# A change to a kernel

A Trainium2 kernel in raw Bass. Each change is traced through the code before it is run; then its result is given, and at the end why.

## The inputs

From the reference program:

~~~python
kernel_name = 'mk_gnn_preln_d4_gnn_r16_18b6f2'
~~~

The reference program's inputs, by name, type and shape:

~~~text
x: float32 [3125, 128]
src: int32 [100000]
dst: int32 [100000]
edge_attr_16: float32 [100000, 16]
edge_type_8: int32 [100000]
edge_weight: float32 [100000]
L0_gnn_W: float32 [128, 128]
L0_gnn_att_src: float32 [8, 16]
L0_gnn_att_dst: float32 [8, 16]
L0_gnn_bias: float32 [128]
L0_gnn_gamma: float32 [128]
L0_gnn_beta: float32 [128]
L1_gnn_comp1: float32 [8, 8]
L1_gnn_V1: float32 [8, 128, 128]
L1_gnn_bias1: float32 [128]
L1_gnn_comp2: float32 [8, 8]
L1_gnn_V2: float32 [8, 128, 128]
L1_gnn_bias2: float32 [128]
L2_gnn_Wq: float32 [128, 512]
L2_gnn_bq: float32 [512]
L2_gnn_Wk: float32 [128, 512]
L2_gnn_bk: float32 [512]
L2_gnn_Wv: float32 [128, 512]
L2_gnn_bv: float32 [512]
L2_gnn_Wskip: float32 [128, 128]
L2_gnn_bskip: float32 [128]
L2_gnn_Wbeta: float32 [384]
L2_gnn_gn_weight: float32 [128]
L2_gnn_gn_bias: float32 [128]
L2_gnn_gn_mean_scale: float32 [128]
L3_gnn_ee_w1: float32 [16, 128]
L3_gnn_ee_b1: float32 [128]
L3_gnn_ee_g1: float32 [128]
L3_gnn_ee_bb1: float32 [128]
L3_gnn_ee_w2: float32 [128, 128]
L3_gnn_ee_b2: float32 [128]
L3_gnn_mlp_w1: float32 [128, 128]
L3_gnn_mlp_b1: float32 [128]
L3_gnn_mlp_g1: float32 [128]
L3_gnn_mlp_bb1: float32 [128]
L3_gnn_mlp_w2: float32 [128, 128]
L3_gnn_mlp_b2: float32 [128]
L3_gnn_mlp_g2: float32 [128]
L3_gnn_mlp_bb2: float32 [128]
~~~

## The kernel

This version passes the check below. Parts that the changes do not touch are left out, as marked.

~~~python
from contextlib import ExitStack
import concourse.bass as bass
from concourse import mybir
F32 = mybir.dt.float32
I32 = mybir.dt.int32
ALU = mybir.AluOpType
ACT = mybir.ActivationFunctionType
AX_X = mybir.AxisListType.X
P = 128
N = 3125
E = 100000
D = 128
# ... lines 13 to 18 left out
K = 2 * SS
SETS = K // 8
NQ = 4
JB = 104
assert ST + NT - 1 <= SS and SS == 4 * JB and SETS % NQ == 0
# ... lines 24 to 29 left out
def build(nc, t, out):
    ctx = ExitStack()
    with ctx:
# ... lines 33 to 35 left out
        def sem(name):
            stage_sems.append(nc.alloc_semaphore(name=name))
            return stage_sems[-1]
# ... lines 39 to 62 left out
        PS = ctx.enter_context(nc.psum_tensor("PS", [P, 4096], F32))
# ... lines 64 to 71 left out
        spill0 = dram("spill0", [SETS, P, 8 * 136])
        spill2 = dram("spill2", [SETS, P, 8 * 129])
# ... lines 74 to 77 left out
        attr_slots = dram("attr_slots", [SETS, 8, 16, P])
# ... lines 79 to 89 left out
        def load_tiles(eng, row, at, top):
            _, values = nc.values_load_multi_w_load_instructions(row[0:1, bass.ds(at, 4)], engines=[eng], min_val=0, max_val=top,
# ... lines 92 to 104 left out
        def stage_setup():
            s_x, s_row, s_zero = sem("s_x"), sem("s_row"), sem("s_zero")
# ... lines 107 to 123 left out
            with nc.Block() as block:
                @block.sync
                def _(sp):
                    sp.dma_start(last_i, t["dst"][:, SUPER - 1:SUPER].rearrange("s o -> o s"),
                                 allow_slow_non_contiguous=True).then_inc(s_row, 16)
                    sp.wait_ge(s_zero, 1)
# ... lines 130 to 166 left out
                def _(dve):
                    ch = Chain("c_setup", dve)
                    dve.memset(X[:, (NT - 1) * D:NW], 0.0).then_inc(s_zero, 1)
# ... lines 170 to 175 left out
                    dve.wait_ge(s_row, 16)
# ... lines 177 to 286 left out
        def project_tiles(pe, srcT, w, s_out, s_in=None):
            for g in range(7):
                if s_in is not None:
# ... lines 290 to 301 left out
        def gather_sets(pool, name, table, idx, G, width, idx_now, full, frees):
            row = table.shape[1]
# ... lines 304 to 306 left out
            def two_rounds(i, last):
                for r in range(2):
                    for q in range(NQ):
# ... lines 310 to 321 left out
                        for k in range(8 * q, 8 * q + 8):
                            pool.indirect_dma_start(
                                out=G[:, k * width:k * width + row], out_offset=None, in_=table,
# ... lines 325 to 327 left out
            rounds = SETS // NQ
# ... lines 329 to 332 left out
        def each_set(eng, step, between=()):
            at = 0
            for part in tuple(between) + (None,):
                with eng.Fori(at, at + 2 if part else SETS // NQ - 1) as i:
# ... lines 337 to 341 left out
            i = SETS // NQ - 1
            for q in range(NQ):
                step(i, q, i * NQ + q, NQ - 1 - q)
        def after(i, q, n=1):
            return i + (q + n) // NQ, (q + n) % NQ, i * NQ + (q + n)
        def stage_scores(name, heads, table, width, node_tab, node_w, spill, aside=None):
# ... lines 348 to 365 left out
            with nc.Block() as block:
# ... lines 367 to 398 left out
                def _(sp):
# ... lines 400 to 418 left out
                    for q in range(NQ):
                        sp.wait_ge(spilled[q], 16 * (SETS // NQ) + 16)
# ... lines 421 to 635 left out
        def stage_aggregate(name, acc, chunks, heads=0, spill=None, width=D, table=None, idx=None,
                            edge_w=None):
            W = sum(chunks)
# ... lines 639 to 644 left out
            Y = [A[:, o + 8 * W * i:o + 8 * W * (i + 1)] for i in range(2)] if heads or edge_w is not None else None
            o += 16 * W if Y else 0
            if edge_w is not None:
# ... lines 648 to 652 left out
            RG = 4 if len(chunks) == 2 or edge_w is not None else 8
            full = [sem(f"{name}_g{q}") for q in range(NQ)]
            attr_full = [sem(f"{name}_at{q}") for q in range(NQ)]
            m_done, y_done, sum_done, add_done, z_done, r_done = (sem(name + x) for x in
# ... lines 657 to 662 left out
            with nc.Block() as block:
                @block.sync
                def _(sp):
                    if spill is not None:
                        with sp.Fori(0, SETS // NQ) as i:
# ... lines 668 to 674 left out
                    if edge_w is not None:
                        sp.wait_ge(s_ones, 1)
                        with sp.Fori(0, SETS // NQ) as i:
# ... lines 678 to 683 left out
                if heads:
                    @block.gpsimd
                    def _(pool):
                        pool.sem_inc(y_done, CR)
                        with pool.Fori(0, SETS // NQ) as i:
# ... lines 689 to 708 left out
                if table is not None:
                    @block.gpsimd
                    def _(pool):
                        gather_sets(pool, name, table, idx, G, width, idx_now, full,
                                    [(sum_done, 4) if edge_w is None else (r_done, 1)])
                @block.scalar
                def _(act):
                    if heads == 4:
                        act.sem_inc(ya_done, CR)
                        with act.Fori(0, SETS // NQ) as i:
# ... lines 719 to 731 left out
                    if edge_w is not None:
                        act.sem_inc(r_done, CR)
                        with act.Fori(0, SETS // NQ) as i:
                            for q in range(NQ):
# ... lines 736 to 749 left out
                                ins.then_inc(r_done, 1)
                @block.tensor
                def _(pe):
                    pe.sem_inc(sum_done, CR)
                    if edge_w is not None:
                        pe.sem_inc(z_done, CR)
                    def features(i, q, s):
                        pe.wait_ge(attr_full[q], i * 16 + 16)
                        pe.wait_ge(r_done, s + (1 - 2 + CR))
# ... lines 759 to 763 left out
                    def step(i, q, s, more):
                        if edge_w is not None:
                            if more:
                                features(*after(i, q))
                            pe.wait_ge(r_done, s + 1 + CR)
                        elif table is not None:
# ... lines 770 to 775 left out
                        for u in range(4):
                            ss = s * 4 + u
                            pe.wait_ge(add_done, ss * 2 + (2 - 2 * RG + CR))
                            for c, wc in enumerate(chunks):
                                b, at = region(q * 4 + u, c), sum(chunks[:c])
# ... lines 781 to 787 left out
                    if edge_w is not None:
# ... lines 789 to 792 left out
                def _(dve):
                    ch = Chain(name + "_c0", dve)
                    ch(dve.memset(ACC, 0.0))
                    if edge_w is not None:
# ... lines 797 to 800 left out
                    dve.sem_inc(add_done, CR)
                    def prepare(i, q, s, load=lambda: None):
                        dve.wait_ge(sum_done, s * 4 + (4 - 8 + CR))
                        if heads:
                            nc.vector.tensor_tensor(v3(M[q % 2]), bc_mid(iota_row[:], 8),
                                                    bc_in(drel[:, bass.ds(s * 8, 8)], P), ALU.is_equal
                                                    ).then_inc(m_done, 1)
                        else:
                            nc.vector.tensor_scalar(dcol[:, 8 * q:8 * q + 8], drel[:, bass.ds(s * 8, 8)], 1.0, None,
                                                    ALU.mult).then_inc(s_v, 1)
                            dve.wait_ge(s_v, s + 1)
                            for k in range(8):
                                c = 8 * q + k
                                ins = nc.vector.tensor_scalar(M[q % 2][:, k * P:(k + 1) * P], iota_row[:],
                                                              dcol[:, c:c + 1], None, ALU.is_equal)
                            ins.then_inc(m_done, 1)
                        tiles = load()
                        return tiles
                    def add_up(q, s, tiles):
                        for u, n in enumerate(tiles):
                            ss = s * 4 + u
                            dve.wait_ge(sum_done, ss + 1 + CR)
                            if heads == 8:
                                dve.wait_ge(add_done, ss * 2 + CR)
                                a = ACC[:, bass.ds(n * W, W)]
                                b = region(q * 4 + u, 0)
                                nc.vector.tensor_tensor(a, a, PS[:, b:b + W], ALU.add).then_inc(add_done, 2)
                                continue
                            for v in range(2):
                                dve.wait_ge(add_done, ss * 2 + (v - 1 + CR))
                                lo, hi = ((0, W // 2), (W // 2, W))[v]
                                b = region(q * 4 + u, v if lead == 2 else 0) + (0 if lead == 2 else lo)
                                a = ACC[:, bass.ds(n * W + lo, hi - lo)]
                                nc.vector.tensor_tensor(a, a, PS[:, b:b + hi - lo], ALU.add).then_inc(add_done, 1)
                    def tiles_of(s):
                        return load_tiles(mybir.EngineType.DVE, ntile, s * 4, NT - 1)
                    def step(i, q, s, more):
                        if more:
                            tiles = prepare(*after(i, q), lambda: tiles_of(s))
                        else:
                            tiles = tiles_of(s)
                        add_up(q, s, tiles)
                    prepare(0, 0, 0)
                    each_set(dve, step)
            return ACC
        def stage_gat(ad, aside):
            LAG, RG = 8, 16
            CH = SETS // 4
            DEN = 3200
            B7 = PS[:, 3584:4096]
            G = A[:, 256:256 + RG * 1088]
            o = 256 + RG * 1088
            DB = [A[:, o + 1024 * i:o + 1024 * (i + 1)] for i in range(2)]
            MT = [A[:, o + 2048 + 1024 * i:o + 3072 + 1024 * i] for i in range(2)]
            M = [A[:, o + 4096 + 1024 * i:o + 5120 + 1024 * i] for i in range(2)]
            assert o + 6144 <= 24576
            Y = [att[:, 1024 * i:1024 * (i + 1)] for i in range(2)]
            E = [att[:, 2048 + 256 * i:2304 + 256 * i] for i in range(2)]
            EX = [att[:, 2560 + 256 * i:2816 + 256 * i] for i in range(2)]
            XS, SC, DX = (att[:, 3072 + 256 * i:3328 + 256 * i] for i in range(3))
            RST = att[:, 3840:4097]
            KEY = [att[:, 4104 + 128 * i:4232 + 128 * i] for i in range(2)]
            FM, LM = att[:, 4360:4488], att[:, 4488:4616]
            pq, f8 = att[:, 4616:4620], att[:, 4624:4632]
            e1 = [att[:, 4640 + 64 * i:4704 + 64 * i] for i in range(2)]
            zeros = att[:, 4768:5280]
            o = 5280
            T33, L33, R33 = (att[0:2, o + 136 * i:o + 136 * i + 132] for i in range(3))
            o += 408
            F32_, LB, RB, PV, QV = (att[0:2, o + 128 * i:o + 128 * (i + 1)] for i in range(5))
            o += 640
            OH, BD = att[0:2, o:o + 128], att[0:2, o + 128:o + 136]
            mx, dd, fx = (att[0:2, o + 136 + 4 * i:o + 140 + 4 * i] for i in range(3))
            delta = att[0:2, o + 148:o + 150]
            r0 = att[0:2, o + 152:o + 152 + CH]
            assert o + 200 <= 6656
            kf, kl, cont = (HT[0:2, K * i:K * (i + 1)] for i in range(3))
            link, back = A[0:2, 28800:28800 + K], A[0:2, 29632:29632 + K]
            full = [sem(f"f_g{q}") for q in range(RG)]
            s_db = [sem(f"f_db{q}") for q in range(2)]
# ... lines 881 to 889 stand in the diff
                return kf[:, 32 * c:32 * c + 1]
            def step_of(s):
                return (s // 4 - 1, s % 4) if 4 <= s < SETS + 4 else (None, None)
            with nc.Block() as block:
                @block.sync
                def _(sp):
                    def load_dst(s):
                        sp.dma_start(DB[s % 2], rows[0:1, s * 1024:(s + 1) * 1024].to_broadcast([P, 1024])
                                     ).then_inc(s_db[s % 2], 16)
                    def load_key(c):
                        for h in range(4):
                            sp.dma_start(KEY[c % 2][32 * h:32 * h + 32, :], slots[32 * c:32 * c + 32, :]
                                         ).then_inc(s_kd[c % 2], 16)
                    load_dst(0)
                    load_dst(1)
                    sp.dma_start(kf, slots[:, 0:1].rearrange("c o -> o c").to_broadcast([2, K]),
                                 allow_slow_non_contiguous=True).then_inc(s_row, 16)
                    sp.dma_start(kl, slots[:, P - 1:P].rearrange("c o -> o c").to_broadcast([2, K]),
                                 allow_slow_non_contiguous=True).then_inc(s_row, 16)
                    sp.dma_start(r0, drel_rows.rearrange("(c j) e -> c (j e)", j=16)[:, 0:1].rearrange("c o -> o c")
                                 .to_broadcast([2, CH]), allow_slow_non_contiguous=True).then_inc(s_row, 16)
                    load_key(0)
                    load_key(1)
                    aside.loads(sp)
                    for s in range(2, SETS):
                        sp.wait_ge(mt_done, s - 1)
                        load_dst(s)
                        if s % 4 == 3 and 2 <= s // 4 < CH:
                            sp.wait_ge(d_done, s // 4 - 1)
                            load_key(s // 4)
                    aside.stores(sp)
                @block.gpsimd
                def _(pool):
                    for s in range(SETS):
                        if s >= RG:
                            pool.wait_ge(y_done, s - RG + 1)
                        for k in range(8):
                            o = ((s % RG) * 8 + k) * 136
                            pool.indirect_dma_start(
                                out=G[:, o:o + 136], out_offset=None, in_=tab0,
                                in_offset=bass.IndirectOffsetOnAxis(ap=idx_src[:, 8 * s + k:8 * s + k + 1], axis=0)
                            ).then_inc(full[s % RG], 16)
                @block.scalar
                def _(act):
                    def onehots(s):
                        act.wait_ge(s_db[s % 2], 16 * (s // 2 + 1))
                        if s >= 2:
                            act.wait_ge(mm_done, s - 1)
                        nc.scalar.activation(MT[s % 2], DB[s % 2], ACT.Abs, bias=pidx[:, 0:1], scale=-1.0
                                             ).then_inc(s_ab, 1)
                        act.wait_ge(s_ab, s + 1)
                        nc.scalar.activation(MT[s % 2], MT[s % 2], ACT.Relu, bias=ones[:, 0:1], scale=-1.0
                                             ).then_inc(mt_done, 1)
                    onehots(0)
                    for s in range(SETS + 4):
                        if s + 1 < SETS:
                            onehots(s + 1)
                        c, b = step_of(s)
                        if b == 0:
                            act.wait_ge(t1_done, c + 1)
                            if c:
                                act.wait_ge(d_done, c)
                            nc.scalar.copy(XS, B7[:, 128:384]).then_inc(x_done, 1)
                        elif b == 2:
                            act.wait_ge(d_ready, c + 1)
                            nc.scalar.activation(fx, dd, ACT.Exp, scale=flag(c)).then_inc(fx_done, 1)
                        elif b == 3:
                            act.wait_ge(t4_done, c + 1)
                            if c >= 2:
                                act.wait_ge(sum_done, 4 * (c - 1))
                                act.wait_ge(y_done, 4 * (c - 1))
                            nc.scalar.activation(EX[c % 2], B7[:, 128:384], ACT.Exp).then_inc(ex_done, 1)
                @block.vector
                def _(dve):
                    ch = Chain("f_c", dve)
                    relation = aside.vector(dve)
                    dve.memset(zeros, 0.0).then_inc(s_zero, 1)
                    def flags():
                        dve.wait_ge(s_row, 48)
                        ch(dve.memset(cont[:, 0:1], -BIG))
# ... lines 970 to 992 left out
                        ch(dve.tensor_scalar(r, r, -BIG, None, ALU.mult))
                        dve.sem_inc(mask_done, 1)
                    def scans(c):
                        dve.wait_ge(x_done, c + 1)
                        ch(dve.tensor_tensor_scan(SC, RST[:, 0:256], XS, -BIG, ALU.add, ALU.max))
                        dve.tensor_tensor_scan(SC[:, ::-1], RST[:, 1:257][:, ::-1], SC[:, ::-1], -BIG, ALU.add, ALU.max
                                               ).then_inc(f_done, 1)
                    def chain(c):
                        sl = slice(32 * c, 32 * c + 32)
                        t3, r3, l3 = (a.rearrange("p (h j) -> p h j", j=33) for a in (T33, R33, L33))
                        f3, b3, rb3, p3, q3 = (a.rearrange("p (h j) -> p h j", j=32) for a in (F32_, LB, RB, PV, QV))
                        dve.tensor_copy(t3[:, :, 0:1], r3[:, :, 32:33])
                        dve.tensor_copy(l3[:, :, 1:33], bc_mid(link[:, sl], 4))
                        dve.tensor_copy(b3, bc_mid(back[:, sl], 4))
                        dve.tensor_scalar(OH, iota_row[0:2, :], r0[:, c:c + 1], None, ALU.is_equal)
                        dve.wait_ge(t2_done, c + 1)
                        dve.tensor_copy(t3[:, :, 1:33], B7[0:2, 256:384].rearrange("p (h j) -> p h j", j=32))
                        ch(dve.tensor_copy(F32_, B7[0:2, 128:256]))
                        dve.sem_inc(r_done, 1)
                        dve.tensor_tensor_scan(R33, L33, T33, -BIG, ALU.add, ALU.max)
                        ch(dve.tensor_tensor_scan(RB[:, ::-1], LB[:, ::-1], F32_[:, ::-1], -BIG, ALU.add, ALU.max))
                        ch(dve.tensor_tensor(p3, r3[:, :, 0:32], bc_mid(cont[:, sl], 4), ALU.add))
                        dve.tensor_tensor(q3[:, :, 0:31], rb3[:, :, 1:32], bc_mid(cont[:, 32 * c + 1:32 * c + 32], 4),
                                          ALU.add)
                        ch(dve.tensor_tensor(mx, rb3[:, :, 0], p3[:, :, 0], ALU.max))
                        dve.tensor_tensor(dd, t3[:, :, 0], mx, ALU.subtract).then_inc(d_ready, 1)
                        dve.wait_ge(fx_done, c + 1)
                        dve.scalar_tensor_tensor(BD.rearrange("p (g h) -> p g h", g=2), bc_mid(fx, 2), -1.0,
                                                 bc_in(delta, 4), ALU.add, ALU.mult).then_inc(pq_ready, 1)
                    def maxima(c):
                        dve.wait_ge(t3_done, c + 1)
                        dve.tensor_copy(f8, B7[:, 136:144])
                        ch(dve.tensor_copy(pq, B7[:, 128:132]))
                        dve.sem_inc(p_done, 1)
                        g = [SC[:, 128 * i:128 * (i + 1)] for i in range(2)]
                        dve.scalar_tensor_tensor(g[0], FM, pq[:, 0:1], g[0], ALU.add, ALU.max)
                        ch(dve.scalar_tensor_tensor(g[1], FM, pq[:, 1:2], g[1], ALU.add, ALU.max))
                        dve.scalar_tensor_tensor(g[0], LM, pq[:, 2:3], g[0], ALU.add, ALU.max)
                        ch(dve.scalar_tensor_tensor(g[1], LM, pq[:, 3:4], g[1], ALU.add, ALU.max))
                        if c:
                            dve.wait_ge(t4_done, c)
                        dve.tensor_tensor(DX, XS, SC, ALU.subtract).then_inc(d_done, 1)
                    def rescale(c):
                        n = dve.value_load(ntile[0:1, 16 * c:16 * c + 1], min_val=0, max_val=NT - 1)
                        dve.wait_ge(sum_done, 4 * c)
                        a = PS[:, bass.ds(n * D, D)].rearrange("p (h c) -> p h c", c=16)
                        d = PS[:, bass.ds(n * 8 + DEN, 8)]
                        dve.scalar_tensor_tensor(d, f8, 1.0, d, ALU.add, ALU.mult)
                        ch(dve.scalar_tensor_tensor(a, bc_in(f8, 16), 1.0, a, ALU.add, ALU.mult))
                        dve.sem_inc(scale_done, 1)
                    def weigh(s):
                        if s >= 2:
                            dve.wait_ge(sum_done, s - 1)
                        dve.tensor_tensor(v3(M[s % 2]), bc_mid(iota_row[:], 8), bc_in(drel[:, 8 * s:8 * s + 8], P),
                                          ALU.is_equal).then_inc(m_done, 1)
                        c, q = s // 4, s % 4
                        dve.wait_ge(ex_done, c + 1)
                        dve.wait_ge(full[s % RG], 128 * (s // RG + 1))
                        w = EX[c % 2].rearrange("p (h j) -> p j h", j=32)[:, 8 * q:8 * q + 8, :]
                        g = G[:, (s % RG) * 1088:(s % RG + 1) * 1088].rearrange("p (k f) -> p k f", f=136)
                        dve.tensor_tensor(Y[s % 2].rearrange("p (k h c) -> p k h c", k=8, h=8),
                                          g[:, :, 0:D].rearrange("p k (h c) -> p k h c", h=8), bc_in(w, 16), ALU.mult
                                          ).then_inc(y_done, 1)
                    def scores(s):
                        c, q = s // 4, s % 4
                        if c >= 2:
                            dve.wait_ge(t1_done, c - 1)
                        dve.wait_ge(full[s % RG], 128 * (s // RG + 1))
                        dve.wait_ge(mm_done, s + 1)
                        g = G[:, (s % RG) * 1088:(s % RG + 1) * 1088].rearrange("p (k f) -> p k f", f=136)
                        e3 = e1[s % 2].rearrange("p (k h) -> p k h", h=8)
                        if s >= 2:
                            dve.wait_ge(e_done, s - 1)
                        dve.tensor_tensor(e3, B7[:, 0:64].rearrange("p (k h) -> p k h", h=8), g[:, :, D:D + 8], ALU.add
                                          ).then_inc(read_done, 1)
                        dve.wait_ge(read_done, s + 1)
                        dve.scalar_tensor_tensor(
                            E[c % 2].rearrange("p (h j) -> p j h", j=32)[:, 8 * q:8 * q + 8, :], e3, 0.2, e3,
                            ALU.mult, ALU.max).then_inc(e_done, 1)
                    for s in range(SETS + LAG):
# ... lines 1073 to 1084 stand in the diff
                            relation[s // 20 - 1]()
                @block.tensor
                def _(pe):
                    pe.wait_ge(s_zero, 1)
                    for b in range(7):
                        nc.tensor.matmul(PS[:, b * 512:(b + 1) * 512], ident[:], zeros, start=True, stop=True)
                    def score_products(s):
                        tiles = load_tiles(mybir.EngineType.PE, ntile, s * 4, NT - 1)
                        pe.wait_ge(mt_done, s + 1)
                        c, b = step_of(s - 1)
                        if b is not None:
                            pe.wait_ge((x_done, r_done, p_done, ex_done)[b], c + 1)
                        elif s:
                            pe.wait_ge(read_done, s)
                        for k in range(8):
                            ins = nc.tensor.matmul(B7[:, k * 8:k * 8 + 8], MT[s % 2][:, k * P:(k + 1) * P],
                                                   ad[:, bass.ds(tiles[k // 2] * 8, 8)], start=True, stop=True)
                        ins.then_inc(mm_done, 1)
                    def softmax_step(s):
# ... lines 1104 to 1111 stand in the diff
                                ins = nc.tensor.transpose(B7[:, 128 + 128 * g:256 + 128 * g],
                                                          E[c % 2][:, 128 * g:128 * (g + 1)], ident[:])
                            ins.then_inc(t1_done, 1)
                        elif b == 1:
                            pe.wait_ge(f_done, c + 1)
                            s3 = SC.rearrange("p (g e) -> p g e", g=2)
                            nc.tensor.transpose(B7[0:2, 128:256], s3[:, :, 0], ident[:])
                            nc.tensor.transpose(B7[0:2, 256:384], s3[:, :, P - 1], ident[:]).then_inc(t2_done, 1)
                        elif b == 2:
                            pe.wait_ge(pq_ready, c + 1)
                            nc.tensor.transpose(B7[:, 128:130], PV, ident[0:2, 0:2])
                            nc.tensor.transpose(B7[:, 130:132], QV, ident[0:2, 0:2])
                            nc.tensor.matmul(B7[:, 136:144], OH, BD, start=True, stop=True).then_inc(t3_done, 1)
                        else:
                            pe.wait_ge(d_done, c + 1)
                            for g in range(2):
                                ins = nc.tensor.transpose(B7[:, 128 + 128 * g:256 + 128 * g],
                                                          DX[:, 128 * g:128 * (g + 1)], ident[:])
                            ins.then_inc(t4_done, 1)
                    def sums(s, tiles, half):
                        c, q = s // 4, s % 4
                        for k in range(4 * half, 4 * half + 4):
                            n, m = tiles[k // 2], M[s % 2][:, k * P:(k + 1) * P]
                            w = EX[c % 2].rearrange("p (h j) -> p j h", j=32)[:, 8 * q + k, :]
                            nc.tensor.matmul(PS[:, bass.ds(n * D, D)], m, Y[s % 2][:, k * P:(k + 1) * P],
                                             start=False, stop=True, skip_group_check=True)
                            ins = nc.tensor.matmul(PS[:, bass.ds(n * 8 + DEN, 8)], m, w,
                                                   start=False, stop=True, skip_group_check=True)
                        if half:
                            ins.then_inc(sum_done, 1)
# ... lines 1142 to 1153 stand in the diff
        def stage_sum(name, table, rel, aside=None):
            RG, RM, GROUPS_N = 16, 4, -(-ST // 4)
            G = A[:, 0:RG * 1024]
            M = [att[:, 1024 * i:1024 * (i + 1)] for i in range(RM)]
            src, typ = HT[:, 0:2 * ST].bitcast(I32), HT[:, 2 * ST:4 * ST].bitcast(I32)
            pos = HT[0:1, 2368:2368 + SS].bitcast(I32)
            zeros = A[:, 30208:30720]
            full = [sem(f"{name}_g{q}") for q in range(RG)]
            s_ix, s_rows, s_pos = sem(name + "_ix"), sem(name + "_rows"), sem(name + "_pos")
            m_done, sum_done, s_zero = sem(name + "_m"), sem(name + "_s"), sem(name + "_z")
            with nc.Block() as block:
                @block.sync
                def _(sp):
                    sp.dma_start(src, t["src_t"]).then_inc(s_ix, 16)
                    if rel:
                        sp.dma_start(typ, t["etype_t"]).then_inc(s_ix, 16)
                    if aside:
                        aside.loads(sp)
                        aside.slots(sp)
                        aside.stores(sp)
                if aside:
                    @block.scalar
                    def _(act):
                        aside.scalar(act)
                @block.gpsimd
                def _(pool):
                    pool.wait_ge(s_rows, 1)
                    for g in range(GROUPS_N):
                        if g >= RG:
                            pool.wait_ge(sum_done, g - RG + 7)
                        for c in range(8 * g, min(8 * g + 8, 2 * ST)):
                            o = (c % (8 * RG)) * D
                            pool.indirect_dma_start(
                                out=G[:, o:o + D], out_offset=None, in_=table,
                                in_offset=bass.IndirectOffsetOnAxis(ap=src[:, c:c + 1], axis=0)
                            ).then_inc(full[g % RG], 16)
                @block.vector
                def _(dve):
                    parts = aside.vector(dve) if aside else {}
                    if rel:
                        dve.wait_ge(s_ix, 32)
                        dve.scalar_tensor_tensor(src, src, float(R_REL), typ, ALU.mult, ALU.add).then_inc(s_rows, 1)
                    else:
                        dve.wait_ge(s_ix, 16)
                        dve.sem_inc(s_rows, 1)
                    dve.tensor_scalar(pos, estep[:], 4 * RG - 1, None, ALU.bitwise_and).then_inc(s_pos, 1)
                    dve.memset(zeros, 0.0).then_inc(s_zero, 1)
                    for s in range(SETS):
                        if s in parts:
                            parts[s]()
                        m = M[s % RM]
                        if s >= RM:
                            dve.wait_ge(sum_done, s - RM + 1)
                        if rel:
                            for k in range(8):
                                c = s * 8 + k
                                ins = dve.tensor_scalar(m[:, k * P:(k + 1) * P], iota_row[:], drel[:, c:c + 1],
                                                        wgt[:, c:c + 1], ALU.is_equal, ALU.mult)
                        else:
                            ins = dve.tensor_tensor(v3(m), bc_mid(iota_row[:], 8), bc_in(drel[:, s * 8:s * 8 + 8], P),
                                                    ALU.is_equal)
                        ins.then_inc(m_done, 1)
                @block.tensor
                def _(pe):
                    parts = aside.tensor(pe) if aside else {}
                    pe.wait_ge(s_zero, 1)
                    for b in range(7):
                        nc.tensor.matmul(PS[:, b * 512:(b + 1) * 512], ident[:], zeros, start=True, stop=True)
                    pe.wait_ge(s_pos, 1)
                    for s in range(SETS):
                        if s in parts:
                            parts[s]()
                        tiles = load_tiles(mybir.EngineType.PE, ntile, s * 4, NT - 1)
                        at = load_tiles(mybir.EngineType.PE, pos, s * 4, 4 * RG - 1)
                        pe.wait_ge(m_done, s + 1)
                        if s < GROUPS_N:
                            pe.wait_ge(full[s % RG], 128 * (s // RG) + 16 * min(8, 2 * ST - 8 * s))
                        for u, (n, e) in enumerate(zip(tiles, at)):
                            acc = PS[:, bass.ds(n * D, D)]
                            for g in range(2):
# ... lines 1234 to 1239 left out
        def bn_vector(dve, ch, Z, gamma, beta, v, mean_scale=None, by_group=None):
# ... lines 1241 to 1244 left out
            if mean_scale is not None:
# ... lines 1246 to 1256 left out
            if by_group is None:
# ... lines 1258 to 1262 left out
        def bn_sems(name):
            return tuple(sem(f"{name}_bn{x}") for x in ("z", "cen", "sq", "sum", "var", "std"))
# ... lines 1265 to 1707 left out
        class EdgeStatistics:
            def __init__(self):
                (self.s_ld, self.s_m, self.s_cen, self.s_gm, self.s_g, self.s_r, self.s_rc, self.s_t, self.s_tw, self.s_v,
                 self.s_var, self.s_std, self.s_row, self.s_row2, self.s_sl) = (
                    sem("e_" + x) for x in ("ld", "m", "cen", "gm", "g", "r", "rc", "t", "tw", "v", "var", "std",
                                            "row", "row2", "sl"))
# ... lines 1714 to 1720 left out
                self.row = B[0:1, o + 1024:o + 1152]
# ... lines 1722 to 1731 left out
            def slots(self, sp):
                with sp.Fori(0, SETS) as s:
# ... lines 1734 to 1737 left out
            def stores(self, sp):
                sp.wait_ge(self.s_sl, 16 * 4 * SETS)
                sp.wait_ge(self.s_row, 1)
                sp.dma_start(small[16:17, 0:D], self.row).then_inc(self.s_row2, 16)
# ... lines 1742 to 1770 left out
            def vector(self, dve):
                ch = Chain("e_c", dve)
                mean, std, row, cov = self.mean, self.std, self.row, self.cov
# ... lines 1774 to 1793 left out
                def fold():
# ... lines 1795 to 1808 left out
                    ch(dve.tensor_tensor(row, PS[0:1, 3584:3584 + D], self.b1[0:1, :], ALU.add))
                    ch(dve.tensor_tensor(row, self.b1[0:1, :], row, ALU.subtract))
                    ch(dve.tensor_tensor(row, row, std[0:1, :], ALU.mult))
                    dve.tensor_tensor(row, row, self.bb1[0:1, :], ALU.add).then_inc(self.s_row, 1)
# ... lines 1813 to 1948 left out
~~~

## The check

Each version is built for the chip and then run in the instruction-level simulator with its race detector on. The run must end, and the outputs must be finite and agree with the reference within bounds. A version can fail by a data race, a semaphore race, a deadlock, NaN or inf, wrong values, a read of memory that it has not written, or a refusal by the build. The simulator fills memory that was never written with NaN and refuses most reads of bytes that still belong to an earlier tile.

## Change 1, to the kernel above

~~~diff
--- before.py
+++ after.py
@@ -881,9 +881,9 @@
             s_kd = [sem(f"f_kd{q}") for q in range(2)]
             (mt_done, s_ab, mm_done, read_done, e_done, t1_done, x_done, mask_done, f_done, t2_done, r_done, d_ready,
              fx_done, pq_ready, t3_done, p_done, d_done, t4_done, ex_done, scale_done, m_done, y_done, sum_done,
-             s_zero, s_row, s_lk) = (sem("f_" + x) for x in (
+             s_zero, s_row) = (sem("f_" + x) for x in (
                  "mt", "ab", "mm", "rd", "e", "t1", "x", "mask", "f", "t2", "r", "dr", "fx", "pr", "t3", "p", "d", "t4",
-                 "ex", "sc", "m", "y", "sum", "z", "row", "lk"))
+                 "ex", "sc", "m", "y", "sum", "z", "row"))
             rows = drel_rows.rearrange("j e -> (j e)").unsqueeze(0)
             slots = key_rows.rearrange("j (g e) -> (j g) e", g=2)
             def flag(c):
@@ -1073,12 +1073,12 @@
                         if s == 3:
                             flags()
                         c, b = step_of(s)
-                        if s >= LAG and s % 4 == 0:
-                            rescale((s - LAG) // 4)
                         if b is not None:
                             (masks, scans, chain, maxima)[b](c)
                         if s >= LAG:
                             weigh(s - LAG)
+                        if s >= LAG and s % 4 == 0:
+                            rescale((s - LAG) // 4)
                         if s < SETS:
                             scores(s)
                         if s in (20, 40, 60, 80):
@@ -1104,8 +1104,8 @@
                         c, b = step_of(s)
                         if s < SETS:
                             pe.wait_ge(read_done, s + 1)
-                        elif b:
-                            pe.wait_ge((x_done, r_done, p_done)[b - 1], c + 1)
+                        else:
+                            pe.wait_ge((ex_done, x_done, r_done, p_done)[b], c + 1 if b else c)
                         if b == 0:
                             pe.wait_ge(e_done, 4 * c + 4)
                             for g in range(2):
@@ -1142,12 +1142,14 @@
                     for s in range(SETS + LAG):
                         if s < SETS:
                             score_products(s)
+                        if s >= SETS and step_of(s)[1] is not None:
+                            softmax_step(s)
                         if s >= LAG:
                             tiles = load_tiles(mybir.EngineType.PE, ntile, (s - LAG) * 4, NT - 1)
                             pe.wait_ge(scale_done, (s - LAG) // 4 + 1)
                             pe.wait_ge(y_done, s - LAG + 1)
                             sums(s - LAG, tiles, 0)
-                        if step_of(s)[1] is not None:
+                        if s < SETS and step_of(s)[1] is not None:
                             softmax_step(s)
                         if s >= LAG:
                             sums(s - LAG, tiles, 1)
~~~

### Trace

1. Hunks, in order.
   - Hunk 1 drops `s_lk` and its name string `"lk"` from the semaphore tuple of `stage_gat`.
   - Hunk 2 moves DVE `rescale` (PS banks 0-6, `f8`, `scale_done`) behind the masks/scans/chain/maxima call and behind `weigh` (M, Y, `m_done`, `y_done`).
   - Hunk 3 gives the tail of `softmax_step` a wait for b == 0: `ex_done` at c.
   - Hunk 4 runs `softmax_step` before `sums(...,0)` when s >= SETS, which changes bank 7 traffic.

2. Tuple lengths. The old names are 25 before `s_lk` and 26 with it. The new strings are "mt" to "t4" (18), then ex, sc, m, y, sum, z, row (7): 25. The names are 18 up to `t4_done`, then `ex_done, scale_done, m_done, y_done, sum_done, s_zero, s_row` (7): 25. No printed line uses `s_lk`. Lines 970 to 992 are left out, so a use there cannot be excluded.

3. Sizes: SS = 416, K = 832, SETS = 104, LAG = 8. `step_of` gives c = 25, b = 0..3 at s = 104..107.

4. Can `weigh(4c)` run before `rescale(c)` without losing a guard? At s = 8, `weigh(0)` fills M[0] and Y[0] with no earlier reader. At s = 12, `weigh(4)` waits `sum_done` 3, so sums(2), the last reader of M[0] and Y[0], is complete. Set 3 may still run, but it reads index 1. The wait of 4 in `rescale(1)` was stronger than needed here. EX comes under `ex_done` c+1 and G under `full`.

5. Can PE add before the rescaling? `pe.wait_ge(scale_done, (s - LAG) // 4 + 1)` stands in front of every sums call, beside the `y_done` wait. `rescale(c)` itself waits `sum_done` 4c, so sets up to 4c-1 are in and 4c is blocked until `scale_done`. Banks 0-6 have one user at a time. Meanwhile PE writes only B7, columns 3584 and up, while DEN + 8n ends at 3400 in bank 6.

6. Is `f8` still the right chunk? `maxima(c)` writes it at s = 4c+7 and `ch` on the following copy closes it. `rescale(c)` reads it at 4c+8, and the next write is at 4c+11. The call now ahead of it is `masks(c+1)`. Its body is left out, but `masks(0)` at s = 4 already runs with no rescale before it.

7. Could the later rescale make a cycle? At s = 12 DVE needs `ex_done` 2 for `weigh(4)`. ACT at s = 11 waits `t4_done` 2, which PE gives in `softmax_step(11)` after `d_done` 2 and `read_done` 12, both from DVE s = 11. `rescale(1)` then needs `sum_done` 4, from PE s = 11. No side waits on DVE s = 12. For c >= 2, ACT asks only for `sum_done` and `y_done` 4(c-1), which are older.

8. Tail, s = 104. The t1 transposes write B7 128:384, which ACT reads as the t4 result of chunk 24. Formerly `y_done` 97 ahead of them implied `ex_done` 25. The new order lacks that, but the new wait is `ex_done` >= c = 25, exactly chunk 24. The DVE reads of B7 0:64 are closed by `e_done` 4*25+4 = 104. The bank rule, that two engines in one bank and quadrant collide even at disjoint columns (the Trainium skill, PSUM), is met.

9. Tail, s = 105..107. b = 1 waits `x_done` 26 and `f_done` 26, after ACT has copied. b = 2 waits `r_done` 26 and `pq_ready` 26. b = 3 waits `p_done` 26 and `d_done` 26. Each previous reader of bank 7 has finished.

10. Tail deadlock. PE 104 needs `ex_done` 25 and `e_done` 104, both from s = 103 work. `weigh(95)` there needs `sum_done` 94, from PE 101. PE 105 waits `f_done` 26. DVE must first finish `weigh(96)` (95) and `rescale(24)` (96), both met by PE 103. PE 106 waits `pq_ready`. DVE passes `weigh(97)` with `sum_done` 96, then `chain(25)` gets `t2_done` from PE 105 and `fx_done` from ACT. PE 107 waits `d_done` 26. `weigh(98)` needs 97, from PE 105, and `t3_done` comes from PE 106. At 108, `weigh(100)` has `ex_done` 26, since ACT needed `t4_done` 26 from PE 107 and the older `sum_done` 96 and `y_done` 96, and `rescale(25)` has `sum_done` 100 from PE 107. No wait points forward.

11. Does the split call the step twice or skip it? s < SETS keeps the old place and s >= SETS the new one, so it runs exactly once. At s = 108..111 `step_of` gives None. For s < 104, `score_products` still waits `ex_done` when the previous b is 3.

12. Weighing. The riskiest new access is the transposes at s = 104 into bank 7, closed by the `ex_done` wait at 25. What remains open is an unseen use of `s_lk`, which no printed line suggests. The forecast is a pass.

Verdict before the run: it passes the check (chance of passing: 93 in 100).

### Result

The version passed the check. It also gave the right result on a Trainium2 chip.

## Why change 1 passed

A near version failed with a data race:

~~~text
PsumBankConflict: PSUM bank conflict (core 0): Activation READ(PS) and the earlier PE WRITE(PS) both use PSUM bank 7, partitions 0-31, and nothing orders them: the earlier instruction is PE instruction #2685 and engine Activation is only synchronized with PE instructions through #2675.
Prior Instruction I-20367 :  PE Matmult out=[dt.float32@PS_set+3840:[[4096, 128], [1, 128]]] in=[dt.float32@ident_set:[[128, 128], [1, 128]], dt.float32@att_set+2432:[[6656, 128], [1, 128]]] start_tensor_calc=True stop_tensor_calc=True is_transpose=True tile_size=(128, 128) tile_position=(0, 0)  update:S[f_t1]++1
[cut]
~~~

From that version to this one:

~~~diff
--- before.py
+++ after.py
@@ -1105,6 +1105,6 @@
                         if s < SETS:
                             pe.wait_ge(read_done, s + 1)
-                        elif b:
-                            pe.wait_ge((x_done, r_done, p_done)[b - 1], c + 1)
+                        else:
+                            pe.wait_ge((ex_done, x_done, r_done, p_done)[b], c + 1 if b else c)
                         if b == 0:
                             pe.wait_ge(e_done, 4 * c + 4)
~~~

The place most exposed is PE at s = 104, the first tail step. The moved `softmax_step(s)` now issues the chunk-25 transposes into `B7[:, 128:384]` before `sums(96, tiles, 0)`. ACT reads those same columns in `nc.scalar.activation(EX[c % 2], B7[:, 128:384], ACT.Exp)` for chunk 24. In the old order, `pe.wait_ge(y_done, 97)` came first. `weigh(96)` waits `ex_done` 25, so the ACT read was over. In the new order the new entry `ex_done` at `c` = 25 gives that guarantee directly.

The near version lacked only this wait. Its message names a PE transpose with output `PS_set+3840` (3584 + 256), input `att_set+2432` (`E[1]`, g = 1) and update `f_t1`. This is the odd-chunk t1 transpose. Activation is synchronized with PE only through #2675, before #2685. The Activation instruction is cut from the print, but the changed wait acts only at s = 104, and the count fits the chunk-24 Exp, whose newest wait on PE is `t4_done` 25 (its `sum_done` 92 is older): #2675 is the last chunk-24 t4 transpose, #2676 to #2683 are the eight matmuls of `sums(95, tiles, 1)`, and #2684 and #2685 are the two t1 transposes.

The deciding rule is that two engines must be ordered within a PSUM bank and quadrant. It is stated by the message and by the Trainium skill on PSUM. Before s = 104, `score_products` of the step after b = 3 waits `ex_done`. How the near version behaves on a chip is not run.

The trace in hindsight. The forecast was right. Step 8 decided it: the lost `y_done` 97 and the new `ex_done` 25 match the near version's message. Step 10 has one false source: "`weigh(98)` needs 97, from PE 105". `sum_done` 97 comes from `sums(96, tiles, 1)` at PE 104; the wait is met even earlier, so its conclusion stands. Step 2 left a use of `s_lk` in left-out lines open; the pass settles that none breaks the build. Step 6 leaned on `masks(0)` for the unseen body of `masks(c+1)`, a guess; the checker found no fault there. The tuple count of 25, the DEN end at 3400 and the waits of steps 4, 5, 7 and 9 recount correctly.

To carry over. When a PE write into a shared PSUM bank is moved ahead of another block, list the waits in that block which implied, through other engines, that the bank's last reader had finished. Check at the boundary iteration, where the loop's usual wait no longer runs, that a direct wait replaces them.
